# A change to a kernel

A Trainium2 kernel in Tile. Each change is traced through the code before it is run; then its result is given, and at the end why.

## The inputs

The reference program's inputs, by name, type and shape:

~~~text
x: float32 [32, 56, 56, 96]
L0_conv_w_qkv: float32 [96, 288]
L0_conv_b_qkv: float32 [288]
L0_conv_pos_embedding: float32 [13, 13]
L0_conv_w_out: float32 [96, 96]
L0_conv_b_out: float32 [96]
L0_ffn_W1: float32 [384, 96]
L0_ffn_b1: float32 [384]
L0_ffn_W2: float32 [96, 384]
L0_ffn_b2: float32 [96]
L1_conv_ln_gamma: float32 [96]
L1_conv_ln_beta: float32 [96]
L1_conv_W_expand: float32 [96, 192]
L1_conv_W_gate: float32 [96, 192]
L1_conv_A: float32 [192, 16]
L1_conv_B: float32 [192, 16]
L1_conv_C: float32 [192, 16]
L1_conv_D: float32 [192]
L1_conv_W_out: float32 [192, 96]
L1_ffn_W1: float32 [384, 96]
L1_ffn_b1: float32 [384]
L1_ffn_W2: float32 [96, 384]
L1_ffn_b2: float32 [96]
~~~

## The kernel

This version passes the check below.

~~~python
from contextlib import ExitStack
import concourse.bass as bass
import concourse.tile as tile
from concourse import mybir
from concourse.masks import make_identity
from concourse._compat import with_exitstack
F32 = mybir.dt.float32
F16 = mybir.dt.float16
F8 = mybir.dt.float8e5
AF = mybir.ActivationFunctionType
ALU = mybir.AluOpType
AX = mybir.AxisListType
C = 96
HW = 56
WS = 7
SH = 3
NH = 3
HD = 32
HID = 4 * C
E = 2 * C
NS = 16
TP = 2 * HW
G = 7
NBLK = 4
NRP = NBLK * G
NTOK = G * TP
NWB = 16
NPAIR = NWB // 2
W2 = WS * WS
OVER = 64 - W2
HALF = NPAIR * W2
PADW = HW + SH
SPLITS = ((0, 4), (4, 7))
MASKED = -1.0e30
LNC_EPS = 1e-6
LNT_EPS = 1e-5
SSM_EPS = 1e-3
@with_exitstack
def kernel_body(
    ctx: ExitStack,
    tc: tile.TileContext,
    x: bass.AP,
    w_qkv: bass.AP,
    b_qkv: bass.AP,
    pos: bass.AP,
    w_out: bass.AP,
    b_out: bass.AP,
    f0_w1: bass.AP,
    f0_b1: bass.AP,
    f0_w2: bass.AP,
    f0_b2: bass.AP,
    gamma: bass.AP,
    beta: bass.AP,
    w_expand: bass.AP,
    w_gate: bass.AP,
    ssm_a: bass.AP,
    ssm_b: bass.AP,
    ssm_c: bass.AP,
    ssm_d: bass.AP,
    ssm_w_out: bass.AP,
    f1_w1: bass.AP,
    f1_b1: bass.AP,
    f1_w2: bass.AP,
    f1_b2: bass.AP,
    out: bass.AP,
):
    nc = tc.nc
    nimg = x.shape[0]
    nblocks = nimg * NBLK
    const = ctx.enter_context(tc.tile_pool(name="const", bufs=1))
    xpool = ctx.enter_context(tc.tile_pool(name="xpool", bufs=6))
    work = ctx.enter_context(tc.tile_pool(name="work", bufs=1))
    two = ctx.enter_context(tc.tile_pool(name="two", bufs=2))
    three = ctx.enter_context(tc.tile_pool(name="three", bufs=3))
    psum = ctx.enter_context(tc.tile_pool(name="psum", bufs=8, space=bass.MemoryType.PSUM))
    dram = ctx.enter_context(tc.tile_pool(name="dram", bufs=1, space=bass.MemoryType.DRAM))
    def bank(name):
        return psum.tile([128, 512], F32, tag="ps", name=name)
    def block_dmas(img, blk):
        def rows(t, h, n):
            return t[img, h : h + 2 * n].rearrange("(g r) w c -> (r w) g c", r=2)
        def row(t, h):
            return t[img, h]
        h0 = 2 * G * blk + SH
        if h0 + 2 * G <= HW:
            return [(slice(0, TP), slice(0, G), lambda t: rows(t, h0, G))]
        n = (HW - h0) // 2
        wrapped = (h0 + 2 * n + 2) % HW
        return [
            (slice(0, TP), slice(0, n), lambda t: rows(t, h0, n)),
            (slice(0, HW), n, lambda t: row(t, HW - 1)),
            (slice(HW, TP), n, lambda t: row(t, 0)),
            (slice(0, TP), slice(n + 1, G), lambda t: rows(t, wrapped, G - n - 1)),
        ]
    xtiles = {}
    def load(i):
        if i >= nblocks:
            return
        xb = xpool.tile([TP, G, C], F32, tag="xb", name=f"xb_{i}")
        for parts, pairs, src in block_dmas(i // NBLK, i % NBLK):
            nc.sync.dma_start(xb[parts, pairs, :], src(x))
        xtiles[i] = xb
    def store(i):
        xb = xtiles.pop(i)
        for parts, pairs, dst in block_dmas(i // NBLK, i % NBLK):
            nc.sync.dma_start(dst(out), xb[parts, pairs, :])
    load(0)
    ident = const.tile([128, 128], F32, name="ident")
    make_identity(nc, ident)
    neg_half = const.tile([TP, G], F32, name="neg_half")
    nc.gpsimd.memset(neg_half, -0.5)
    wqkv = const.tile([C + 1, 3 * C], F32, name="wqkv")
    nc.scalar.dma_start(wqkv[0:C, :], w_qkv)
    nc.scalar.dma_start(wqkv[C : C + 1, :], b_qkv[None, :])
    wo = const.tile([C + 1, C], F32, name="wo")
    nc.scalar.dma_start(wo[0:C, :], w_out)
    nc.scalar.dma_start(wo[C : C + 1, :], b_out[None, :])
    ffns = []
    for n, (w1, b1, w2, b2) in enumerate(((f0_w1, f0_b1, f0_w2, f0_b2), (f1_w1, f1_b1, f1_w2, f1_b2))):
        w1s = three.tile([128, 3, C], F32, tag="tmp", name=f"w1s_{n}")
        nc.scalar.dma_start(w1s, w1.rearrange("(h p) c -> p h c", p=128))
        pt = bank(f"w1t_{n}")
        for h in range(3):
            nc.tensor.transpose(pt[0:C, h * 128 : (h + 1) * 128], w1s[:, h, :], ident)
        w1q = const.tile([C, HID], F8, name=f"w1q_{n}")
        nc.vector.tensor_copy(w1q, pt[0:C, 0:HID], saturate=False)
        w2s = three.tile([C, HID], F32, tag="tmp", name=f"w2s_{n}")
        nc.scalar.dma_start(w2s, w2)
        pt = bank(f"w2t_{n}")
        for h in range(3):
            nc.tensor.transpose(pt[:, h * C : (h + 1) * C], w2s[:, h * 128 : (h + 1) * 128], ident[0:C, 0:C])
        w2q = const.tile([128, 3, C], F8, name=f"w2q_{n}")
        nc.vector.tensor_copy(w2q, pt[:, 0 : 3 * C].rearrange("p (h c) -> p h c", h=3), saturate=False)
        b1s = const.tile([128, 3], F32, name=f"b1s_{n}")
        nc.scalar.dma_start(b1s, b1.rearrange("(h p) -> p h", p=128))
        b1e = const.tile([128, 3], F8, name=f"b1e_{n}")
        nc.vector.tensor_copy(b1e, b1s, saturate=False)
        b1q = const.tile([128, 3], F32, name=f"b1q_{n}")
        nc.vector.tensor_copy(b1q, b1e)
        b2s = three.tile([TP, C], F32, tag="tmp", name=f"b2s_{n}")
        nc.scalar.dma_start(b2s, b2[None, :].to_broadcast([TP, C]))
        b2e = const.tile([TP, C], F8, name=f"b2e_{n}")
        nc.vector.tensor_copy(b2e, b2s, saturate=False)
        b2q = const.tile([TP, C], F16, name=f"b2q_{n}")
        nc.vector.tensor_copy(b2q, b2e)
        ffns.append((w1q, b1q, w2q, b2q))
    gam = const.tile([C, 1], F32, name="gam")
    nc.scalar.dma_start(gam, gamma[:, None])
    bet = const.tile([C, 1], F32, name="bet")
    nc.scalar.dma_start(bet, beta[:, None])
    weg = const.tile([C, 2 * E], F32, name="weg")
    nc.scalar.dma_start(weg[:, 0:E], w_expand)
    nc.scalar.dma_start(weg[:, E : 2 * E], w_gate)
    wso = const.tile([C, 2, C], F32, name="wso")
    nc.scalar.dma_start(wso, ssm_w_out.rearrange("(h p) c -> p h c", p=C))
    bias1 = const.tile([128, W2], F32, name="bias1")
    nc.vector.memset(bias1, 0.0)
    for iy in range(WS):
        for ix in range(WS):
            for par in range(2):
                p = par * 64 + iy * WS + ix
                eng = nc.scalar if par else nc.sync
                eng.dma_start(
                    bias1[p : p + 1, :].rearrange("p (a b) -> p a b", a=WS),
                    pos[None, WS - 1 - iy : 2 * WS - 1 - iy, WS - 1 - ix : 2 * WS - 1 - ix],
                )
    bias = const.tile([128, NPAIR, W2], F32, name="bias")
    nc.vector.tensor_copy(bias, bias1[:, None, :].to_broadcast([128, NPAIR, W2]))
    cut = (WS - SH) * WS
    mask = const.tile([128, W2], F32, name="mask")
    nc.vector.memset(mask, 0.0)
    nc.vector.memset(mask[:, cut:W2], MASKED)
    low = const.tile([128, W2], F32, name="low")
    nc.vector.memset(low, 0.0)
    nc.vector.memset(low[:, 0:cut], MASKED)
    for par in range(2):
        half = mask[par * 64 : par * 64 + 64, :]
        nc.gpsimd.affine_select(
            out=half, in_=half, pattern=[[0, W2]], compare_op=ALU.is_ge, fill=0.0, base=cut - 1, channel_multiplier=-1
        )
        half = low[par * 64 : par * 64 + 64, :]
        nc.gpsimd.affine_select(
            out=half, in_=half, pattern=[[0, W2]], compare_op=ALU.is_ge, fill=0.0, base=-cut, channel_multiplier=1
        )
    nc.vector.tensor_add(mask, mask, low)
    bias_last = const.tile([128, NPAIR, W2], F32, name="bias_last")
    nc.vector.tensor_copy(bias_last, bias)
    nc.vector.tensor_tensor(
        bias_last[:, NPAIR // 2 :, :],
        bias[:, NPAIR // 2 :, :],
        mask[:, None, :].to_broadcast([128, NPAIR // 2, W2]),
        ALU.add,
    )
    abc = three.tile([C, 3, 2, NS], F32, tag="tmp", name="ssm_abc")
    for n, src in enumerate((ssm_a, ssm_b, ssm_c)):
        nc.scalar.dma_start(abc[:, n], src.rearrange("(h p) s -> p h s", p=C))
    a_t, b_t, c_t = abc[:, 0], abc[:, 1], abc[:, 2]
    d_t = const.tile([C, 2], F32, name="ssm_d")
    nc.scalar.dma_start(d_t, ssm_d.rearrange("(h p) -> p h", p=C))
    powers = work.tile([C, 2, HW, NS], F32, tag="u", name="powers")
    nc.gpsimd.tensor_copy(powers[:, :, 0, :], b_t)
    for t in range(1, HW):
        nc.gpsimd.tensor_tensor(powers[:, :, t, :], powers[:, :, t - 1, :], a_t, ALU.mult)
    nc.gpsimd.tensor_tensor(powers, powers, c_t[:, :, None, :].to_broadcast([C, 2, HW, NS]), ALU.mult)
    taps = three.tile([C, 2, 2 * HW], F32, tag="tmp", name="taps")
    nc.vector.memset(taps, 0.0)
    nc.vector.tensor_reduce(taps[:, :, HW:], powers, op=ALU.add, axis=AX.X)
    nc.vector.scalar_tensor_tensor(taps[:, :, HW], d_t, float(NS), taps[:, :, HW], op0=ALU.mult, op1=ALU.add)
    taps_d = dram.tile([E, 2 * HW], F32, name="taps_d")
    nc.sync.dma_start(taps_d.rearrange("(h p) t -> p h t", p=C), taps)
    toep = const.tile([TP, E, TP], F32, name="toep")
    nc.gpsimd.memset(toep[:, 0 : E // 2, :], 0.0)
    nc.vector.memset(toep[:, E // 2 :, :], 0.0)
    for w in range(HW):
        nc.sync.dma_start(toep[w : w + 1, :, 0:HW], taps_d[None, :, HW - w : 2 * HW - w])
    nc.sync.dma_start(toep[HW:TP, :, HW:TP], toep[0:HW, :, 0:HW])
    xws, prs = [], []
    for n in range(2):
        xw = const.tile([C + 1, NTOK + OVER], F32, name=f"xw_{n}")
        nc.vector.memset(xw[C : C + 1, :], 1.0)
        nc.vector.memset(xw[0:C, NTOK:], 0.0)
        xws.append(xw)
    ot = const.tile([C + 1, 2 * G, HW], F32, name="ot")
    nc.vector.memset(ot[C : C + 1, :, :], 1.0)
    qT = const.tile([C, NTOK + OVER], F32, name="qT")
    nc.vector.memset(qT[:, NTOK:], 0.0)
    for n in range(3):
        pr = const.tile([128, HALF + OVER], F32, name=f"pr_{n}")
        nc.vector.memset(pr[:, HALF:], 0.0)
        prs.append(pr)
    def layernorm(xb, name, scale, shift):
        s = three.tile([TP, G], F32, tag="ln_s", name=f"s_{name}")
        nc.vector.tensor_reduce(s, xb, op=ALU.add, axis=AX.X)
        xc = three.tile([TP, G, C], F32, tag="tmp", name=f"xc_{name}")
        nc.vector.scalar_tensor_tensor(
            xc, s[:, :, None].to_broadcast([TP, G, C]), -1.0 / C, xb, op0=ALU.mult, op1=ALU.add
        )
        sq = three.tile([TP, G, C], F32, tag="tmp", name=f"sq_{name}")
        nc.scalar.activation(sq, xc, AF.Square)
        v = three.tile([TP, G], F32, tag="ln_v", name=f"v_{name}")
        nc.vector.tensor_reduce(v, sq, op=ALU.add, axis=AX.X)
        nc.vector.tensor_scalar(v, v, scale / C, shift, op0=ALU.mult, op1=ALU.add)
        nc.gpsimd.tensor_tensor(v, v, neg_half, ALU.pow)
        nc.gpsimd.tensor_tensor(xc, xc, v[:, :, None].to_broadcast([TP, G, C]), ALU.mult)
        return xc
    def transposed(xn, name):
        banks = []
        for g0, g1 in SPLITS:
            pt = bank(f"tr_{name}_{g0}")
            for g in range(g0, g1):
                nc.tensor.transpose(pt[0:C, (g - g0) * TP : (g - g0 + 1) * TP], xn[:, g, :], ident[0:TP, 0:TP])
            banks.append(pt[0:C, 0 : (g1 - g0) * TP])
        return banks
    def add_to(xb, g0, g1, po):
        nc.vector.tensor_tensor(
            xb[:, g0:g1, :], po[0:TP, 0 : (g1 - g0) * C].rearrange("p (g c) -> p g c", c=C), xb[:, g0:g1, :], ALU.add
        )
    state = {}
    def attention_qkv(i, xn):
        xt = work.tile([C, 2 * G, PADW], F32, tag="xt", name=f"xt_{i}")
        for (g0, g1), pt in zip(SPLITS, transposed(xn, f"a{i}")):
            nc.scalar.copy(xt[:, 2 * g0 : 2 * g1, 0:HW], pt.rearrange("c (h w) -> c h w", w=HW))
        nc.gpsimd.tensor_copy(xt[:, :, HW:PADW], xt[:, :, 0:SH])
        xw = xws[i % 2]
        for wr in range(2):
            nc.scalar.copy(
                xw[0:C, wr * HALF : (wr + 1) * HALF].rearrange("c (w a b) -> c w a b", a=WS, b=WS),
                xt[:, wr * WS : (wr + 1) * WS, SH:PADW].rearrange("c a (w b) -> c w a b", b=WS),
            )
        kT = work.tile([C, NTOK], F32, tag="kT", name=f"kT_{i}")
        for wr in range(2):
            cols = slice(wr * HALF, (wr + 1) * HALF)
            for n, dst in ((0, qT), (1, kT)):
                pq = bank(f"qk_{i}_{wr}_{n}")
                nc.tensor.matmul(pq[0:C, 0:HALF], wqkv[:, n * C : (n + 1) * C], xw[:, cols], start=True, stop=True)
                if n == 0:
                    nc.scalar.copy(dst[:, cols], pq[0:C, 0:HALF])
                else:
                    nc.vector.tensor_copy(dst[:, cols], pq[0:C, 0:HALF])
        v = work.tile([128, NPAIR, C], F32, tag="v", name=f"v_{i}")
        for wr in range(2):
            pv = bank(f"pv_{i}_{wr}")
            for j in range(8):
                w = wr * 8 + j
                p0 = (w % 2) * 64
                nc.tensor.matmul(
                    pv[p0 : p0 + 64, (j // 2) * C : (j // 2 + 1) * C],
                    xw[:, w * W2 : w * W2 + 64],
                    wqkv[:, 2 * C : 3 * C],
                    start=True,
                    stop=True,
                )
            nc.scalar.copy(v[:, wr * 4 : (wr + 1) * 4, :], pv[:, 0 : 4 * C].rearrange("p (w c) -> p w c", c=C))
        state[i] = (v, kT)
    def attention_scores(i):
        v, kT = state[i]
        probs = []
        for h in range(NH):
            ps = bank(f"ps_{i}_{h}")
            hp = slice(h * HD, (h + 1) * HD)
            for w in range(NWB):
                p0 = (w % 2) * 64
                nc.tensor.matmul(
                    ps[p0 : p0 + 64, (w // 2) * W2 : (w // 2 + 1) * W2],
                    qT[hp, w * W2 : w * W2 + 64],
                    kT[hp, w * W2 : (w + 1) * W2],
                    start=True,
                    stop=True,
                )
            pr = prs[h]
            pa = pr[:, 0:HALF]
            p3 = pa.rearrange("p (w k) -> p w k", k=W2)
            bt = bias_last if i % NBLK == NBLK - 1 else bias
            nc.vector.scalar_tensor_tensor(
                pa, ps[:, 0:HALF], float(C) ** -0.5, bt.rearrange("p w k -> p (w k)"), op0=ALU.mult, op1=ALU.add
            )
            mx = three.tile([128, NPAIR], F32, tag="mx", name=f"mx_{i}_{h}")
            nc.vector.tensor_reduce(mx, p3, op=ALU.max, axis=AX.X)
            nc.gpsimd.tensor_tensor(p3, p3, mx[:, :, None].to_broadcast([128, NPAIR, W2]), ALU.subtract)
            nc.scalar.activation(pa, pa, AF.Exp)
            sm = three.tile([128, NPAIR], F32, tag="sm", name=f"sm_{i}_{h}")
            nc.vector.tensor_reduce(sm, p3, op=ALU.add, axis=AX.X)
            nc.vector.reciprocal(sm, sm)
            nc.gpsimd.tensor_tensor(p3, p3, sm[:, :, None].to_broadcast([128, NPAIR, W2]), ALU.mult)
            probs.append(pr)
        state[i] = (v, probs)
    def attention_back(i):
        v, probs = state.pop(i)
        xb = xtiles[i]
        po = [bank(f"av_{i}_{par}") for par in range(2)]
        for h in range(NH):
            pp = bank(f"pp_{i}_{h}")
            for w in range(NWB):
                p0 = (w % 2) * 64
                n0 = (w // 2) * W2
                nc.tensor.matmul(
                    pp[p0 : p0 + 64, n0 : n0 + W2],
                    probs[h][:, n0 : n0 + 64],
                    ident[:, p0 : p0 + W2],
                    start=True,
                    stop=True,
                )
            pT = two.tile([128, HALF], F32, tag="pT", name=f"pT_{i}_{h}")
            if h % 2 == 0:
                nc.scalar.copy(pT, pp[:, 0:HALF])
            else:
                nc.vector.tensor_copy(pT, pp[:, 0:HALF])
            for w in range(NWB):
                p0 = (w % 2) * 64
                n0 = (w // 2) * W2
                nc.tensor.matmul(
                    po[w % 2][h * HD : (h + 1) * HD, n0 : n0 + W2],
                    v[p0 : p0 + W2, w // 2, h * HD : (h + 1) * HD],
                    pT[p0 : p0 + W2, n0 : n0 + W2],
                    start=True,
                    stop=True,
                )
        for wr in range(2):
            rows = slice(wr * WS, (wr + 1) * WS)
            src = [
                po[par][0:C, wr * 4 * W2 : (wr + 1) * 4 * W2].rearrange("c (w a b) -> c w a b", a=WS, b=WS)
                for par in range(2)
            ]
            main = ot[0:C, rows, SH : SH + 7 * WS].rearrange("c a (w b) -> c w a b", b=WS)
            nc.scalar.copy(main[:, 0:7:2], src[0])
            nc.vector.tensor_copy(main[:, 1:7:2], src[1][:, 0:3])
            nc.vector.tensor_copy(ot[0:C, rows, HW - WS + SH : HW], src[1][:, 3, :, 0 : WS - SH])
            nc.vector.tensor_copy(ot[0:C, rows, 0:SH], src[1][:, 3, :, WS - SH : WS])
        for g0, g1 in SPLITS:
            pr = bank(f"pr_{i}_{g0}")
            for g in range(g0, g1):
                nc.tensor.matmul(
                    pr[0:TP, (g - g0) * C : (g - g0 + 1) * C],
                    ot[:, 2 * g : 2 * g + 2, :].rearrange("c h w -> c (h w)"),
                    wo,
                    start=True,
                    stop=True,
                )
            add_to(xb, g0, g1, pr)
    def ffn(i, layer, xn):
        w1q, b1q, w2q, b2q = ffns[layer]
        xb = xtiles[i]
        nm = f"f{layer}_{i}"
        xq = two.tile([C, NTOK], F8, tag="xq", name=f"xq_{nm}")
        for (g0, g1), pt in zip(SPLITS, transposed(xn, nm)):
            nc.scalar.copy(xq[:, g0 * TP : g1 * TP], pt, saturate=False)
        for g0, g1 in SPLITS:
            n = (g1 - g0) * TP
            h16 = two.tile([128, 3, 4 * TP], F16, tag="h16", name=f"h16_{nm}_{g0}")
            hq = two.tile([128, 3, 4 * TP], F8, tag="hq", name=f"hq_{nm}_{g0}")
            for hc in range(3):
                ph = bank(f"ph_{nm}_{g0}_{hc}")
                nc.tensor.matmul(
                    ph[:, 0:n], w1q[:, hc * 128 : (hc + 1) * 128], xq[:, g0 * TP : g1 * TP], start=True, stop=True
                )
                nc.scalar.copy(h16[:, hc, 0:n], ph[:, 0:n])
                nc.vector.tensor_scalar(
                    h16[:, hc, 0:n], h16[:, hc, 0:n], b1q[:, hc : hc + 1], 0.0, op0=ALU.add, op1=ALU.max
                )
            nc.vector.tensor_copy(hq[:, :, 0:n], h16[:, :, 0:n], saturate=False)
            py = bank(f"py_{nm}_{g0}")
            for g in range(g1 - g0):
                for hc in range(3):
                    nc.tensor.matmul(
                        py[0:TP, g * C : (g + 1) * C],
                        hq[:, hc, g * TP : (g + 1) * TP],
                        w2q[:, hc, :],
                        start=(hc == 0),
                        stop=(hc == 2),
                    )
            y16 = two.tile([TP, 4, C], F16, tag="y16", name=f"y16_{nm}_{g0}")
            ng = g1 - g0
            nc.scalar.copy(y16[:, 0:ng, :], py[0:TP, 0 : ng * C].rearrange("p (g c) -> p g c", c=C))
            nc.vector.tensor_tensor(
                y16[:, 0:ng, :], y16[:, 0:ng, :], b2q[:, None, :].to_broadcast([TP, ng, C]), ALU.add
            )
            nc.gpsimd.tensor_tensor(xb[:, g0:g1, :], xb[:, g0:g1, :], y16[:, 0:ng, :], ALU.add)
    def expand(i, xn, u, gt):
        xs = work.tile([C, NTOK], F32, tag="xs", name=f"xs_{i}")
        for (g0, g1), pt in zip(SPLITS, transposed(xn, f"e{i}")):
            nc.scalar.activation(xs[:, g0 * TP : g1 * TP], pt, AF.Identity, bias=bet, scale=gam)
        for g in range(G):
            pu = bank(f"pu_{i}_{g}")
            nc.tensor.matmul(pu[0:TP, 0 : 2 * E], xs[:, g * TP : (g + 1) * TP], weg, start=True, stop=True)
            rp = (i % NBLK) * G + g
            nc.vector.tensor_copy(u[:, rp, :], pu[0:TP, 0:E])
            nc.scalar.copy(gt[:, rp, :], pu[0:TP, E : 2 * E])
    def scan(n, u, gt):
        for blk in range(NBLK):
            part = gt[:, blk * G : (blk + 1) * G, :]
            nc.scalar.activation(part, part, AF.Sigmoid)
        for e0 in range(0, E, 16):
            py = bank(f"scan_{n}_{e0}")
            for e in range(16):
                nc.tensor.matmul(
                    py[0:TP, e * NRP : (e + 1) * NRP], toep[:, e0 + e, :], u[:, :, e0 + e], start=True, stop=True
                )
            part = gt[:, :, e0 : e0 + 16]
            nc.vector.tensor_tensor(
                part, py[0:TP, 0 : 16 * NRP].rearrange("p (e r) -> p r e", r=NRP), part, ALU.mult
            )
    def contract(i, gt):
        xb = xtiles[i]
        for g0, g1 in SPLITS:
            po = bank(f"so_{i}_{g0}")
            for ga in range(g0, g1, 2):
                gb = min(ga + 2, g1)
                pt = bank(f"gt_{i}_{ga}")
                for g in range(ga, gb):
                    for hf in range(2):
                        n0 = ((g - ga) * 2 + hf) * TP
                        nc.tensor.transpose(
                            pt[0:C, n0 : n0 + TP],
                            gt[:, (i % NBLK) * G + g, hf * C : (hf + 1) * C],
                            ident[0:TP, 0:TP],
                        )
                gT = two.tile([C, 4 * TP], F32, tag="gT", name=f"gT_{i}_{ga}")
                n = (gb - ga) * 2 * TP
                nc.scalar.copy(gT[:, 0:n], pt[0:C, 0:n])
                for g in range(ga, gb):
                    for hf in range(2):
                        n0 = ((g - ga) * 2 + hf) * TP
                        nc.tensor.matmul(
                            po[0:TP, (g - g0) * C : (g - g0 + 1) * C],
                            gT[:, n0 : n0 + TP],
                            wso[:, hf, :],
                            start=(hf == 0),
                            stop=(hf == 1),
                        )
            add_to(xb, g0, g1, po)
    u = work.tile([TP, NRP, E], F32, tag="u", name="u")
    gt = work.tile([TP, NRP, E], F32, tag="gt", name="gt")
    for i in range(nblocks + NBLK + 1):
        j, k = i - 1, i - 1 - NBLK
        in_a, in_b, in_c = i < nblocks, 0 <= j < nblocks, 0 <= k < nblocks
        if in_a:
            xa = layernorm(xtiles[i], f"a{i}", 1.0, LNC_EPS)
        if in_b:
            xf = layernorm(xtiles[j], f"f{j}", 1.0, LNT_EPS)
        if in_c:
            contract(k, gt)
        if in_a:
            attention_qkv(i, xa)
        if in_c:
            xc = layernorm(xtiles[k], f"g{k}", 1.0, LNT_EPS)
        if in_b:
            ffn(j, 0, xf)
        if in_a:
            attention_scores(i)
        if in_b:
            xe = layernorm(xtiles[j], f"e{j}", 1.0 + SSM_EPS, SSM_EPS * LNC_EPS)
        if in_c:
            ffn(k, 1, xc)
            store(k)
        load(i + 1)
        if in_b:
            expand(j, xe, u, gt)
            if j % NBLK == NBLK - 1:
                scan(j // NBLK, u, gt)
        if in_a:
            attention_back(i)
_INS = [
    "x",
    "L0_conv_w_qkv",
    "L0_conv_b_qkv",
    "L0_conv_pos_embedding",
    "L0_conv_w_out",
    "L0_conv_b_out",
    "L0_ffn_W1",
    "L0_ffn_b1",
    "L0_ffn_W2",
    "L0_ffn_b2",
    "L1_conv_ln_gamma",
    "L1_conv_ln_beta",
    "L1_conv_W_expand",
    "L1_conv_W_gate",
    "L1_conv_A",
    "L1_conv_B",
    "L1_conv_C",
    "L1_conv_D",
    "L1_conv_W_out",
    "L1_ffn_W1",
    "L1_ffn_b1",
    "L1_ffn_W2",
    "L1_ffn_b2",
]
def kernel(**inputs):
    import numpy as _np
    import concourse.bacc as _bacc
    import concourse.tile as _tile
    from concourse import mybir as _mybir
    from concourse.bass_utils import run_bass_kernel_spmd as _run
    nc = _bacc.Bacc("TRN2", target_bir_lowering=False, num_devices=1)
    arrays, args = {}, []
    for name in _INS:
        a = _np.ascontiguousarray(inputs[name])
        arrays[f"in_{name}_dram"] = a
        args.append(nc.dram_tensor(f"in_{name}_dram", a.shape, _mybir.dt.from_np(a.dtype), kind="ExternalInput").ap())
    shape = inputs["x"].shape
    args.append(nc.dram_tensor("out_0_dram", shape, _mybir.dt.float32, kind="ExternalOutput").ap())
    with _tile.TileContext(nc) as tc:
        kernel_body(tc, *args)
    r = _run(nc, [arrays], core_ids=[0])
    return r.results[0]["out_0_dram"]
~~~

## The check

Each version is built for the chip and then run in the instruction-level simulator with its race detector on. The run must end, and the outputs must be finite and agree with the reference within bounds. A version can fail by a data race, a semaphore race, a deadlock, NaN or inf, wrong values, a read of memory that it has not written, or a refusal by the build. The simulator fills memory that was never written with NaN and refuses most reads of bytes that still belong to an earlier tile. Tile gives a tile its slot at its first write; tiles of one tag take their slots in the order in which the code first writes them, while other ready work may be reordered; a deadlock over slots is found when the kernel is built.

## Change 1, to the kernel above

~~~diff
--- before.py
+++ after.py
@@ -18,6 +18,9 @@
 HD = 32
 HID = 4 * C
 E = 2 * C
+EH = E // 2
+RS = 64
+UNIT = 16
 NS = 16
 TP = 2 * HW
 G = 7
@@ -197,7 +200,10 @@
     a_t, b_t, c_t = abc[:, 0], abc[:, 1], abc[:, 2]
     d_t = const.tile([C, 2], F32, name="ssm_d")
     nc.scalar.dma_start(d_t, ssm_d.rearrange("(h p) -> p h", p=C))
-    powers = work.tile([C, 2, HW, NS], F32, tag="u", name="powers")
+    us = [const.tile([128, NRP, E], F32, name=f"u_{n}") for n in range(2)]
+    gts = [const.tile([128, NRP, 2, EH], F32, name=f"gt_{n}") for n in range(2)]
+    powers = us[1][0:C].rearrange("p a b -> p (a b)")[:, 0 : 2 * HW * NS]
+    powers = powers.rearrange("p (h t s) -> p h t s", h=2, s=NS)
     nc.gpsimd.tensor_copy(powers[:, :, 0, :], b_t)
     for t in range(1, HW):
         nc.gpsimd.tensor_tensor(powers[:, :, t, :], powers[:, :, t - 1, :], a_t, ALU.mult)
@@ -206,14 +212,16 @@
     nc.vector.memset(taps, 0.0)
     nc.vector.tensor_reduce(taps[:, :, HW:], powers, op=ALU.add, axis=AX.X)
     nc.vector.scalar_tensor_tensor(taps[:, :, HW], d_t, float(NS), taps[:, :, HW], op0=ALU.mult, op1=ALU.add)
+    nc.vector.tensor_scalar_mul(taps, taps, 0.5)
     taps_d = dram.tile([E, 2 * HW], F32, name="taps_d")
     nc.sync.dma_start(taps_d.rearrange("(h p) t -> p h t", p=C), taps)
-    toep = const.tile([TP, E, TP], F32, name="toep")
-    nc.gpsimd.memset(toep[:, 0 : E // 2, :], 0.0)
-    nc.vector.memset(toep[:, E // 2 :, :], 0.0)
+    toep_t = const.tile([128, E * HW + RS - HW], F32, name="toep")
+    nc.vector.memset(toep_t[:, E * HW :], 0.0)
+    toep = toep_t[:, 0 : E * HW].rearrange("p (e t) -> p e t", t=HW)
     for w in range(HW):
-        nc.sync.dma_start(toep[w : w + 1, :, 0:HW], taps_d[None, :, HW - w : 2 * HW - w])
-    nc.sync.dma_start(toep[HW:TP, :, HW:TP], toep[0:HW, :, 0:HW])
+        eng = nc.scalar if w % 2 else nc.sync
+        eng.dma_start(toep[w : w + 1, :, :], taps_d[None, :, HW - w : 2 * HW - w])
+    nc.sync.dma_start(toep[RS : RS + HW, :, :], toep[0:HW, :, :])
     xws, prs = [], []
     for n in range(2):
         xw = const.tile([C + 1, NTOK + OVER], F32, name=f"xw_{n}")
@@ -224,6 +232,8 @@
     nc.vector.memset(ot[C : C + 1, :, :], 1.0)
     qT = const.tile([C, NTOK + OVER], F32, name="qT")
     nc.vector.memset(qT[:, NTOK:], 0.0)
+    xs = const.tile([C, G, 2, RS], F32, name="xs")
+    nc.vector.memset(xs[:, :, :, HW:], 0.0)
     for n in range(3):
         pr = const.tile([128, HALF + OVER], F32, name=f"pr_{n}")
         nc.vector.memset(pr[:, HALF:], 0.0)
@@ -416,29 +426,67 @@
             )
             nc.gpsimd.tensor_tensor(xb[:, g0:g1, :], xb[:, g0:g1, :], y16[:, 0:ng, :], ALU.add)
     def expand(i, xn, u, gt):
-        xs = work.tile([C, NTOK], F32, tag="xs", name=f"xs_{i}")
         for (g0, g1), pt in zip(SPLITS, transposed(xn, f"e{i}")):
-            nc.scalar.activation(xs[:, g0 * TP : g1 * TP], pt, AF.Identity, bias=bet, scale=gam)
-        for g in range(G):
-            pu = bank(f"pu_{i}_{g}")
-            nc.tensor.matmul(pu[0:TP, 0 : 2 * E], xs[:, g * TP : (g + 1) * TP], weg, start=True, stop=True)
-            rp = (i % NBLK) * G + g
-            nc.vector.tensor_copy(u[:, rp, :], pu[0:TP, 0:E])
-            nc.scalar.copy(gt[:, rp, :], pu[0:TP, E : 2 * E])
+            nc.scalar.activation(
+                xs[:, g0:g1, :, 0:HW],
+                pt.rearrange("c (g r w) -> c g r w", r=2, w=HW),
+                AF.Identity,
+                bias=bet,
+                scale=gam,
+            )
+        for g0 in range(0, G, 2):
+            n = min(2, G - g0)
+            rp = (i % NBLK) * G + g0
+            pu = bank(f"pu_{i}_{g0}")
+            pg = bank(f"pg_{i}_{g0}")
+            for g in range(n):
+                nc.tensor.matmul(
+                    pu[:, g * E : (g + 1) * E],
+                    xs[:, g0 + g, :, :].rearrange("c r w -> c (r w)"),
+                    weg[:, 0:E],
+                    start=True,
+                    stop=True,
+                )
+                for r in range(2):
+                    for eh in range(2):
+                        nc.tensor.matmul(
+                            pg[eh * RS : (eh + 1) * RS, (g * 2 + r) * EH : (g * 2 + r + 1) * EH],
+                            xs[:, g0 + g, r, :],
+                            weg[:, E + eh * EH : E + (eh + 1) * EH],
+                            start=True,
+                            stop=True,
+                        )
+            nc.vector.tensor_copy(u[:, rp : rp + n, :], pu[:, 0 : n * E].rearrange("p (g e) -> p g e", e=E))
+            nc.scalar.activation(
+                gt[:, rp : rp + n, :, :],
+                pg[:, 0 : n * E].rearrange("p (g r e) -> p g r e", r=2, e=EH),
+                AF.Tanh,
+                scale=0.5,
+            )
     def scan(n, u, gt):
-        for blk in range(NBLK):
-            part = gt[:, blk * G : (blk + 1) * G, :]
-            nc.scalar.activation(part, part, AF.Sigmoid)
-        for e0 in range(0, E, 16):
-            py = bank(f"scan_{n}_{e0}")
-            for e in range(16):
-                nc.tensor.matmul(
-                    py[0:TP, e * NRP : (e + 1) * NRP], toep[:, e0 + e, :], u[:, :, e0 + e], start=True, stop=True
-                )
-            part = gt[:, :, e0 : e0 + 16]
-            nc.vector.tensor_tensor(
-                part, py[0:TP, 0 : 16 * NRP].rearrange("p (e r) -> p r e", r=NRP), part, ALU.mult
-            )
+        for e0 in range(0, EH, UNIT):
+            py = [bank(f"scan_{n}_{e0}_{r}") for r in range(2)]
+            for e in range(UNIT):
+                for r in range(2):
+                    for eh in range(2):
+                        ch = eh * EH + e0 + e
+                        nc.tensor.matmul(
+                            py[r][eh * RS : (eh + 1) * RS, e * NRP : (e + 1) * NRP],
+                            toep_t[r * RS : r * RS + HW, ch * HW : ch * HW + RS],
+                            u[r * RS : r * RS + HW, :, ch],
+                            start=True,
+                            stop=True,
+                        )
+            for r in range(2):
+                part = gt[:, :, r, e0 : e0 + UNIT]
+                nc.vector.scalar_tensor_tensor(
+                    part,
+                    part,
+                    1.0,
+                    py[r][:, 0 : UNIT * NRP].rearrange("p (e q) -> p q e", q=NRP),
+                    op0=ALU.add,
+                    op1=ALU.mult,
+                )
     def contract(i, gt):
         xb = xtiles[i]
         for g0, g1 in SPLITS:
@@ -447,29 +495,25 @@
                 gb = min(ga + 2, g1)
                 pt = bank(f"gt_{i}_{ga}")
                 for g in range(ga, gb):
-                    for hf in range(2):
-                        n0 = ((g - ga) * 2 + hf) * TP
-                        nc.tensor.transpose(
-                            pt[0:C, n0 : n0 + TP],
-                            gt[:, (i % NBLK) * G + g, hf * C : (hf + 1) * C],
-                            ident[0:TP, 0:TP],
-                        )
-                gT = two.tile([C, 4 * TP], F32, tag="gT", name=f"gT_{i}_{ga}")
-                n = (gb - ga) * 2 * TP
-                nc.scalar.copy(gT[:, 0:n], pt[0:C, 0:n])
+                    for r in range(2):
+                        half = pt[0:C, (g - ga) * 256 : (g - ga + 1) * 256].rearrange("c (h r w) -> c h r w", h=2, r=2)
+                        nc.tensor.transpose(half[:, :, r, :], gt[:, (i % NBLK) * G + g, r, :], ident)
+                gT = two.tile([C, 2, 2, 2, HW], F32, tag="gT", name=f"gT_{i}_{ga}")
+                n = gb - ga
+                nc.scalar.copy(
+                    gT[:, 0:n].rearrange("c g h r w -> c (g h r) w"),
+                    pt[0:C, 0 : n * 256].rearrange("c (s w) -> c s w", w=RS)[:, :, 0:HW],
+                )
                 for g in range(ga, gb):
-                    for hf in range(2):
-                        n0 = ((g - ga) * 2 + hf) * TP
+                    for eh in range(2):
                         nc.tensor.matmul(
                             po[0:TP, (g - g0) * C : (g - g0 + 1) * C],
-                            gT[:, n0 : n0 + TP],
-                            wso[:, hf, :],
-                            start=(hf == 0),
-                            stop=(hf == 1),
+                            gT[:, g - ga, eh, :, :].rearrange("c r w -> c (r w)"),
+                            wso[:, eh, :],
+                            start=(eh == 0),
+                            stop=(eh == 1),
                         )
             add_to(xb, g0, g1, po)
-    u = work.tile([TP, NRP, E], F32, tag="u", name="u")
-    gt = work.tile([TP, NRP, E], F32, tag="gt", name="gt")
     for i in range(nblocks + NBLK + 1):
         j, k = i - 1, i - 1 - NBLK
         in_a, in_b, in_c = i < nblocks, 0 <= j < nblocks, 0 <= k < nblocks
@@ -478,7 +522,7 @@
         if in_b:
             xf = layernorm(xtiles[j], f"f{j}", 1.0, LNT_EPS)
         if in_c:
-            contract(k, gt)
+            contract(k, gts[(k // NBLK) % 2])
         if in_a:
             attention_qkv(i, xa)
         if in_c:
@@ -494,6 +538,7 @@
             store(k)
         load(i + 1)
         if in_b:
+            u, gt = us[(j // NBLK) % 2], gts[(j // NBLK) % 2]
             expand(j, xe, u, gt)
             if j % NBLK == NBLK - 1:
                 scan(j // NBLK, u, gt)
~~~

### Trace

1. Hunks in order.
- Constants: EH=96, RS=64, UNIT=16.
- `us` (2× [128,28,192] F32) and `gts` (2× [128,28,2,96] F32) join `const`; `powers` becomes a view of `us[1]`; tag "u" loses `powers`.
- `taps` is halved; `toep` becomes a view of `toep_t` [128, 192·56+8]; the body memsets go, a tail memset comes; row DMAs alternate scalar/sync; the copy goes to partitions 64..119.
- `xs` becomes const [96,7,2,64], columns 56..63 zeroed.
- `expand`: new `xs` layout, banks `pu` and `pg`, Tanh into `gt`.
- `scan`: Sigmoid removed, two banks `py[r]`, 64-column weight slices, `(part+1)*py`.
- `contract`: transposes into strided `half[:, :, r, :]`, `gT` [96,2,2,2,56].
- `work` tiles `u` and `gt` removed; the loop picks `us`/`gts` by image parity.

2. Does SBUF still fit? The Trainium skill, page "SBUF — State Buffer", gives 224 KiB active per partition, about 208 KiB (212992 B) after the descriptor scratch. A tile with fewer partitions still takes its bytes on every partition. All sizes below are bytes per partition, padded to 32.

Old `const` apart from `toep`:
- ident 512, neg_half 32, wqkv 1152, wo 384: 2080.
- Per ffn: w1q 384, w2q 288, b1s/b1e/b1q 96, b2e 96, b2q 192 = 1056; two make 2112.
- gam and bet 64, weg 1536, wso 768: 2368.
- bias1 224, bias 1568, mask 224, low 224, bias_last 1568, ssm_d 32: 3840.
- xw: (784+15)·4 = 3196 → 3200, three times with qT: 9600; ot 14·56·4 = 3136; pr 407·4 = 1628 → 1632 ×3 = 4896.
- Sum: 28032.

The two `xw` tiles and three `pr` tiles come from loops. They are all live at once in a bufs=1 pool in the passing code, and they carry distinct `name=` values, so each is counted. The same reading gives `us` and `gts` four separate slots.

3. New `const` tiles:
- us: 28·192·4 = 21504 each, 43008.
- gts: 28·2·96·4 = 21504 each, 43008.
- toep_t: (10752+8)·4 = 43040.
- xs: 7·2·64·4 = 3584.
- Sum 132640, so `const` totals 160672.

Other pools:
- xpool: 6·2688 = 16128.
- work: xt 14·59·4 = 3304 → 3328, kT 3136, v 3072: 9536.
- two: pT 1568, xq 784 → 800, h16 2688, hq 1344, y16 768, gT 2·2·2·56·4 = 1792; sum 8960, ×2 = 17920.
- three: tmp 2688, ln_s/ln_v/mx/sm 128; ×3 = 8448.

New total: 160672+16128+9536+17920+8448 = 212704 B. Against about 212,800 this leaves about 100 B.

4. Cross-check with the passing version: toep 192·112·4 = 86016, const 114048, work 9536+21504+21504+3136 = 55680, total 212224 B. That version built, so the limit is at least 212224. The new total is 480 B higher and under 212992. The skill's figure is approximate and any scratch tile inside `make_identity` is not printed, so the sum closes narrowly but inside the stated size.

5. `powers` takes 2·56·16 = 1792 of 5376 elements of `us[1][0:96]`. Slice t=0 is written by `tensor_copy`, each later t from t−1, so every element is written before `tensor_reduce`. `us[1]` is next written in `expand` for image 1, and Tile tracks that WAR on the same tile. The removed "u" tag sharing carried only a slot wait, which this replaces.

6. Are `toep_t` reads all written? `toep_t[r*64 : r*64+56, ch*56 : ch*56+64]`.
- ch=0 reads columns 0..63; ch=100 reads 5600..5663; ch=191 reads 10696..10759.
- Columns 0..10751 on partitions 0..55 come from the 56 row DMAs, and on 64..119 from the copy. Columns 10752..10759 come from `memset(toep_t[:, E*HW:], 0.0)`.
- Partitions 56..63 and 120..127 of the body are unwritten and never read, as K=56.
- The 8 extra columns produce output partitions eh·64+56..63, finite values from the next channel's taps.

Row w holds taps[56−w+t], which is zero for t<w and the lag t−w tap otherwise, as before.

7. `expand`.
- `pt` has columns (g, r·56+w), matching `c (g r w)`. `xs[...,56:64]` is zero from the memset.
- g0 = 0, 2, 4, 6 with n = 2, 2, 2, 1; rp+n ends at 28 for block 3.
- `pu`: M=128, columns up to 384; partition r·64+w, all 128 written.
- `pg`: partitions eh·64.., columns (g·2+r)·96 up to 384; both halves are written for each column range, so the read `pg[:, 0:n*192]` is covered.
- Every matmul has start and stop. The Trainium skill, page "PSUM — Partial Sum Buffer", says a first matmul clears bits, not data, so earlier results survive.
- All operands start at partition 0: one row tile.
- Pad partitions give u=0 and tanh(0)=0.

8. Values: sigmoid(z) = (1+tanh(z/2))/2. `gt` holds tanh(0.5z), the scan forms (gt+1)·y, and y is linear in the taps halved after D·NS is added. The product equals sigmoid·y. The `taps` scaling is on VectorE after the `scalar_tensor_tensor`, a dependency Tile tracks.

9. Is there a bank conflict in `scan`? The PSUM page warns that different row tiles may not write one bank together. Row tile is r (operands at partition 0 or 64), and the output is `py[r]`, a separate live tile per r. Within one bank, eh changes only the column tile. Across e0 trips, a reused slot waits for its release after the VectorE read. Columns reach 16·28 = 448 ≤ 512. The `scalar_tensor_tensor` has one PSUM input and one SBUF input, both at partition 0. `py[r]` partition eh·64+t, channel eh·96+e0+e matches `gt[eh*64+t, rp, r, e0+e]`. e0 runs 0..80, covering 96. Two banks live at once fit in 8.

10. `contract`. Input `gt[:, rp, r, :]` is [128,96]; the output is 96 partitions × 128 columns in order (eh, w). `half[:, :, r, :]` gives w = 256/4 = 64, runs at h·128+r·64, fp32, inside one bank (g−ga=1 ends at 512). It is a two-run output pattern; the pairing rule for transposes concerns 1- and 2-byte elements only. Whether the builder's `transpose` accepts a 3-D output is not printed. Both r fill all 256 columns. The copy with s=(g h r) takes 0:56 and drops the pad. `gT[:, g-ga, eh]` gives tokens r·56+w, and `wso[:, eh]` is rows eh·96+p of the weight. The two-matmul group closes before the next start in `po`; the transposes write `pt`, another bank.

11. Parity. Image 0: j=0..3 at i=1..4 use `gts[0]`, scan at i=4; k=0..3 at i=5..8 read `gts[0]`. Image 1 expands into index 1 at i=5..8. Image 2 rewrites index 0 from i=9, after k=3 at i=8. The shared `xs` is rewritten per block behind tracked WAR edges.

12. Weighing. No certain fault appeared in coverage, layout, banks or values. The riskiest new access is the 64-column read of `toep_t` at ch=191, closed by `nc.vector.memset(toep_t[:, E * HW :], 0.0)`. The remaining risks are build refusals: about 100 B of SBUF margin, and the strided transpose output. The printed lines support neither as a failure, so a pass is forecast.

Verdict before the run: it passes the check (chance of passing: 62 in 100).

### Result

The version passed the check. It also gave the right result on a Trainium2 chip.

## Why change 1 passed

A near version read memory that it had not written, or went out of bounds:

~~~text
RuntimeError: Attempt to read data for psum tensor scan_0_0_0_2256 (id: 168) accessed memory that's potentially conflicting with
  - tr_e2_0_1771 (line 81, id: 120)
  - pu_3_0_2205 (line 81, id: 160)
~~~

From that version to this one:

~~~diff
--- before.py
+++ after.py
@@ -216,5 +216,7 @@
     taps_d = dram.tile([E, 2 * HW], F32, name="taps_d")
     nc.sync.dma_start(taps_d.rearrange("(h p) t -> p h t", p=C), taps)
-    toep = const.tile([128, E, HW], F32, name="toep")
+    toep_t = const.tile([128, E * HW + RS - HW], F32, name="toep")
+    nc.vector.memset(toep_t[:, E * HW :], 0.0)
+    toep = toep_t[:, 0 : E * HW].rearrange("p (e t) -> p e t", t=HW)
     for w in range(HW):
         eng = nc.scalar if w % 2 else nc.sync
@@ -470,6 +472,6 @@
                         ch = eh * EH + e0 + e
                         nc.tensor.matmul(
-                            py[r][eh * RS : eh * RS + HW, e * NRP : (e + 1) * NRP],
-                            toep[r * RS : r * RS + HW, ch, :],
+                            py[r][eh * RS : (eh + 1) * RS, e * NRP : (e + 1) * NRP],
+                            toep_t[r * RS : r * RS + HW, ch * HW : ch * HW + RS],
                             u[r * RS : r * RS + HW, :, ch],
                             start=True,
@@ -477,10 +479,10 @@
                         )
             for r in range(2):
-                part = gt[0 : RS + HW, :, r, e0 : e0 + UNIT]
+                part = gt[:, :, r, e0 : e0 + UNIT]
                 nc.vector.scalar_tensor_tensor(
                     part,
                     part,
                     1.0,
-                    py[r][0 : RS + HW, 0 : UNIT * NRP].rearrange("p (e q) -> p q e", q=NRP),
+                    py[r][:, 0 : UNIT * NRP].rearrange("p (e q) -> p q e", q=NRP),
                     op0=ALU.add,
                     op1=ALU.mult,
~~~

The weakest place is the read of `py[r][:, 0 : UNIT * NRP]` in `scan`, which covers all 128 partitions. The deciding rule is the check's, and the message shows it applied: most reads of bytes that still belong to an earlier tile are refused.

The matmul output `py[r][eh * RS : (eh + 1) * RS, ...]` keeps it right. Its 64-column weight slice `ch * HW : ch * HW + RS` writes partitions 0..63 for eh=0 and 64..127 for eh=1. For ch=191 the slice covers columns 10696..10759, and the last 8 are written by `nc.vector.memset(toep_t[:, E * HW :], 0.0)`. The pad results land in `gt` partitions 56..63 and 120..127, and `contract` drops them with `[:, :, 0:HW]`.

The near version wrote `py[r][eh * RS : eh * RS + HW, ...]`, partitions 0..55 and 64..119, but read `py[r][0 : RS + HW, ...]`, partitions 0..119. Partitions 56..63 had no writer under the new name. The message names `scan_0_0_0`, the first scan bank, against the earlier tiles `tr_e2_0` and `pu_3_0`. It names no partitions; 56..63 follow from the code. The original kernel wrote and read the same `py[0:TP]`, with no gap. No chip run of the near version is shown.

The trace in hindsight. The forecast was right. Step 6 decided it: the 8 extra columns "produce output partitions eh·64+56..63". Step 9 never tied this to the 128-partition read of `py[r]`, and step 12 ranked the `toep_t` read as riskiest instead.

One phrase in step 6 is false: "finite values from the next channel's taps" fails for ch=191, whose columns 10752..10759 are zeros from the memset.

The totals 212704 B and 212224 B recount correctly. Step 2 inferred separate slots for tiles made in loops, step 4 rested on the unprinted `make_identity`, and step 10 left the strided transpose output open. The build and the chip result settle the space doubt and the transpose doubt.

To carry over. When a change packs 56-row results at a 64-partition stride in one PSUM tile and reads them with a single instruction, list the partitions the matmuls write and check that the read's range has no gap. If a weight slice is widened to fill the gap, check who writes its last columns.
